# A change to a kernel

A Trainium2 kernel in raw Bass. Each change is traced through the code before it is run; then its result is given, and at the end why.

## The inputs

From the reference program:

~~~python
kernel_name = 'mk_macaron_d1_jaxref_r8_d56d55'
_drawn_inputs = setup_inputs
def setup_inputs(seed: int=0):
    np.random.seed(seed)
    _w = jnp.asarray
    def _L0_attn_setup():
        import jax, jax.numpy as jnp
        import numpy as np
        import math
        N_EMBD = 128
        N_HEAD = 16
        BLOCK_SIZE = 128
        B, T = (4, 128)
        key = jax.random.key(seed)
        ks = jax.random.split(key, 7)
        C = N_EMBD
        return {'x': jax.random.normal(ks[0], (B, T, C), dtype=jnp.float32), 'Wqk': jax.random.normal(ks[1], (C, 2 * C), dtype=jnp.float32) * 0.02, 'bqk': jnp.zeros((2 * C,), dtype=jnp.float32), 'Wgate': jax.random.normal(ks[2], (C, N_HEAD), dtype=jnp.float32) * 0.02, 'bgate': jnp.zeros((N_HEAD,), dtype=jnp.float32), 'Wproj': jax.random.normal(ks[3], (C, C), dtype=jnp.float32) * 0.02, 'bproj': jnp.zeros((C,), dtype=jnp.float32)}
    _L0_attn_in = _L0_attn_setup()
    def _L0_ffn_setup():
        import jax, jax.numpy as jnp
        import numpy as np
        B, T, D, E = (4, 128, 128, 8)
        HD = 4 * D
        key = jax.random.key(seed)
        k1, k2, k3, k4 = jax.random.split(key, 4)
        std = 0.5 * D ** (-0.5)
        bound = 3.0 ** 0.5 * std
        x = jax.random.normal(k1, (B, T, D), dtype=jnp.float32)
        router_w = jax.random.normal(k2, (E, D), dtype=jnp.float32) * 0.02
        expert_fc = jax.random.uniform(k3, (E, D, HD), dtype=jnp.float32, minval=-bound, maxval=bound)
        expert_proj = jax.random.normal(k4, (E, D, HD), dtype=jnp.float32) * 0.02
        return {'x': x, 'router_w': router_w, 'expert_fc': expert_fc, 'expert_proj': expert_proj}
    _L0_ffn_in = _L0_ffn_setup()
    _d = {'L0_attn_x': _L0_attn_in['x'], 'L0_attn_Wqk': _L0_attn_in['Wqk'], 'L0_attn_bqk': _L0_attn_in['bqk'], 'L0_attn_Wgate': _L0_attn_in['Wgate'], 'L0_attn_bgate': _L0_attn_in['bgate'], 'L0_attn_Wproj': _L0_attn_in['Wproj'], 'L0_attn_bproj': _L0_attn_in['bproj'], 'L0_ffn_router_w': _L0_ffn_in['router_w'], 'L0_ffn_expert_fc': _L0_ffn_in['expert_fc'], 'L0_ffn_expert_proj': _L0_ffn_in['expert_proj']}
    _x0 = _d['L0_attn_x']
    _d['L0_attn_x'] = jax.random.normal(jax.random.fold_in(jax.random.key(seed), 1), (8, 512, 128), dtype=_x0.dtype)
    del _x0
    return _d
def setup_inputs(seed=0):
    import zlib
    import numpy as np
    out = dict(_drawn_inputs(seed))
    spreads = {'L0_attn_bqk': (0.0, 0.8), 'L0_attn_bgate': (0.0, 0.8), 'L0_attn_bproj': (0.0, 0.1)}
    factors = {'L0_attn_Wqk': 8.0, 'L0_attn_Wgate': 8.0, 'L0_attn_Wproj': 8.0}
    for name, (base, spread) in spreads.items():
        noise = np.random.default_rng([zlib.crc32(name.encode()), seed]).standard_normal(out[name].shape)
        drawn = base * np.exp(spread * noise) if base else spread * noise
        out[name] = jnp.asarray(drawn.astype(out[name].dtype))
    for name, factor in factors.items():
        out[name] = (out[name] * factor).astype(out[name].dtype)
    return out
~~~

## The kernel

This version passes the check below. Parts that the changes do not touch are left out, as marked.

~~~python
import concourse.bass as bass
from concourse import mybir
from contextlib import ExitStack
B, T, C = 8, 512, 128
N_TILES = B * T // 128
N_HEADS, HEAD = 16, 8
WINDOWS = [max(4, 128 // 2 ** h) for h in range(N_HEADS)]
DENSE = 4
LIGHT = N_HEADS - DENSE
LC = LIGHT * HEAD
SHIFTS = 4
E, HID = 8, 512
KT = HID // 128
HALVES = 2
TH = N_TILES // HALVES
BH = B // HALVES
NBH = TH + E - 1
NB = HALVES * NBH
SCALE = HEAD ** -0.5
EPS = 1e-5
BIG = 1e30
NP = NB // 2
CROSS = NBH // 2
LQ, DK, LK, GL = 0, LC, LC + DENSE * HEAD, LC + C
QKG = LC + C + N_HEADS
UNITS = 7
GROUP = list(range(0, TH + 1, 2))
GROUPS, RG = len(GROUP) - 1, 2
FIRST = (slice(0, TH // 2), slice(TH // 2, TH))
OUT_BANK = (2, 6)
PAD = 8
PREV = [min(w, 128) for w in WINDOWS[:DENSE]]
SCORE_AT = []
for h in range(DENSE):
    SCORE_AT.append((h // 2, 0 if h % 2 == 0 else 128 + PREV[h - 1]))
BANK_COLS = [sum(128 + PREV[h] for h in (0, 1)), sum(128 + PREV[h] for h in (2, 3))]
CONST = {"ident": 128, "below": 128, "first_of_ties": E, "block_no": NBH, "full_blocks": TH,
# ... lines 38 to 42 left out
CONST_COLS = _at
SOON = CONST_AT["mask_first"][0]
def macaron(nc, x_in, w_qkg, b_qkg, w_q4, w_k4, b_q4, b_k4, w_proj, b_proj, w_router, w_fc, w_out, consts, out):
    f32, bf16, i32, u32 = mybir.dt.float32, mybir.dt.bfloat16, mybir.dt.int32, mybir.dt.uint32
    ALU, ACT, AX = mybir.AluOpType, mybir.ActivationFunctionType, mybir.AxisListType
    ds = bass.ds
    ctx = ExitStack()
    with ctx:
        def sb(name, shape, dt=f32):
            return ctx.enter_context(nc.sbuf_tensor(name, shape, dt))
        def sem(name):
            return ctx.enter_context(nc.semaphore(name))
        bank = [ctx.enter_context(nc.psum_tensor(f"bank{i}", [128, 512], f32)) for i in range(8)]
# ... lines 56 to 78 left out
        def const(name):
            a, b = CONST_AT[name]
            return cst[:, a:b]
# ... lines 82 to 88 left out
        before = sb("before", [128, E, TH])
# ... lines 90 to 127 left out
        P = sb("P", [128, 2, DENSE, 256])
        PT = sb("PT", [128, 2, DENSE, 2, 128])
# ... lines 130 to 139 left out
        rows_d = nc.dram_tensor("rows_d", [NB * 128, C], f32, kind="Internal")
        y_d = nc.dram_tensor("y_d", [NB * 128, C], f32, kind="Internal")
        k_d = nc.dram_tensor("k_d", [PAD + B * T, LC], f32, kind="Internal")
# ... lines 143 to 149 left out
        att_w_s = sem("attention_weights_loaded")
# ... lines 151 to 154 left out
        xres_s = sem("residual_updated")
        cent_s = sem("rows_centred")
        sq_s = sem("squares_ready")
        var_s = sem("squares_summed")
# ... lines 159 to 177 left out
        bias_s = sem("output_bias_added")
# ... lines 179 to 207 left out
        def span(h):
            return slice(h * TH, (h + 1) * TH)
        def probs_after(i, n):
            return 16 * i + 4 + 2 * n
        def batch(i):
            return slice(4 * i, 4 * i + 4)
        def len_of(tiles):
            return tiles.stop - tiles.start
        def runs(lo, hi, alone):
            cuts = sorted({lo, hi, *(c for a in alone for c in (a, a + 1) if lo <= c <= hi)})
            return list(zip(cuts, cuts[1:]))
        def ahead(i, n, k):
            i, n = i + (n + k) // UNITS, (n + k) % UNITS
            return (i, n) if i < B else None
        def unit(n):
            if n == 0:
                return 0, [(h, h * 128, 128) for h in range(DENSE)]
            t, k = (n + 1) // 2, (n - 1) % 2
            return t, [(h, SCORE_AT[h][1], 128 + PREV[h]) for h in (2 * k, 2 * k + 1)]
        block = ctx.enter_context(nc.Block())
        def normalise_batch(eng, i):
            eng.wait_ge(rstd_s, 6 if i >= BH else 4 + i // 2)
            if i:
                eng.wait_ge(a_px_s, i)
            eng.tensor_tensor(xb[:, :, :], xn[:, ds(i * 4, 4), :],
                              rstd[:, ds(i * 4, 4)].unsqueeze(2).to_broadcast([128, 4, C]), ALU.mult).then_inc(xb_s, 1)
        def light_products(eng, i, u):
            lq = qkg[:, u, :, LQ:LQ + LC]
            eng.wait_ge(ks_s[u], (i // 2 + 1) * 32 * SHIFTS)
            if i:
                eng.wait_ge(lsc_s, i)
            eng.tensor_tensor(prod4[:, :, :, :], ks4[:, u, :, :, :],
                              lq[:, :, 0:HEAD].unsqueeze(1).to_broadcast([128, SHIFTS, 4, HEAD]), ALU.mult)
            eng.tensor_tensor(prod[:, :, :, :], ks[:, u, :, :, :],
                              lq.unsqueeze(1).to_broadcast([128, SHIFTS, 4, LC]), ALU.mult).then_inc(lprod_s, 1)
        def light_parts(eng, i, u):
            eng.wait_ge(lp_s, i + 1)
            eng.tensor_tensor(part4[:, :, :, :].rearrange("p s t d -> p (s t) d"),
                              ks4[:, u, :, :, :].rearrange("p s t d -> p (s t) d"),
                              pl4[:, 0:SHIFTS, :, 0].rearrange("p s t -> p (s t)").unsqueeze(2).to_broadcast(
                                  [128, SHIFTS * 4, HEAD]), ALU.mult)
            eng.tensor_tensor(part[:, :, :, :].rearrange("p s t (h d) -> p (s t h) d", d=HEAD),
                              ks[:, u, :, :, :].rearrange("p s t (h d) -> p (s t h) d", d=HEAD),
                              pl4[:, SHIFTS:, :, :].rearrange("p s t h -> p (s t h)").unsqueeze(2).to_broadcast(
                                  [128, SHIFTS * 4 * LIGHT, HEAD]), ALU.mult).then_inc(lpart_s, 1)
        @block.sync
        def _(sp):
            for n, tiles in enumerate((*FIRST, span(1))):
                sp.dma_start(x[:, tiles, :], x_v[:, tiles, :]).then_inc(x_in_s[n], 16)
                if n == 0:
                    sp.dma_start(cst[:, 0:SOON], consts[:, 0:SOON]).then_inc(const_s, 16)
                    sp.dma_start(wr[:, :], w_router).then_inc(route_w_s, 16)
            sp.dma_start(cst[:, SOON:], consts[:, SOON:]).then_inc(late_const_s, 16)
            sp.wait_ge(cleared_s, 1)
            for h in range(HALVES):
                sp.dma_start(rows_d[h * NBH * 128:(h + 1) * NBH * 128, :].rearrange("(p n) c -> p n c", p=128),
                             yg[:, 0:NBH, :]).then_inc(zero_s, 16)
            sp.dma_start(k_d[0:PAD, :], yg[0:PAD, 0, 0:LC]).then_inc(zero_s, 16)
            sp.dma_start(fc[:, :, :], w_fc.rearrange("e d h -> d e h")).then_inc(ffn_w_s, 16)
            sp.dma_start(wo[:, :, :, :].rearrange("p e k d -> p (e k) d"),
                         w_out.rearrange("e (k p) d -> p (e k) d", p=128)).then_inc(ffn_w_s, 16)
            for dst, src in ((wqkg, w_qkg), (wq4, w_q4), (wk4, w_k4), (bq4, b_q4), (bk4, b_k4), (wproj, w_proj)):
                sp.dma_start(dst[:, :], src).then_inc(att_w_s, 16)
            sp.dma_start(bqkg[:, :], b_qkg.to_broadcast([128, QKG])).then_inc(att_w_s, 16)
            sp.dma_start(bproj[:, :], b_proj.to_broadcast([128, C])).then_inc(att_w_s, 16)
            def load(j):
                sp.dma_start(xs[:, :, :], rows_d[ds(j * 256, 256), :].rearrange("(u p) c -> p u c", p=128)
                             ).then_inc(ld_s, 16)
            def store(f, j, v):
                sp.wait_ge(y_s, 2 * j + (2 * NP * f + v + 1))
                sp.dma_start(y_d[ds(j * 256 + v * 128, 128), :], ys[:, v, :]).then_inc(st_s[v], 16)
            def ffn(f):
                scattered = 16 * TH * (f + 1)
                def step(j, first=False, last=False):
                    if not first:
                        store(f, j - 1, 1)
                    if not last:
                        sp.wait_ge(px_s, j + (NP * f + 2))
                        load(j + 2)
                    store(f, j, 0)
                sp.wait_ge(scat_s[0], scattered)
                load(0)
                sp.wait_ge(px_s, NP * f + 1)
                load(1)
                step(0, first=True)
                with sp.Fori(1, CROSS - 2) as j:
                    step(j)
                sp.wait_ge(scat_s[1], scattered)
                with sp.Fori(CROSS - 2, NP - 2) as j:
                    step(j)
                step(NP - 2, last=True)
                step(NP - 1, last=True)
                store(f, NP - 1, 1)
            def keys(i, u):
                sp.wait_ge(qkg_s, 2 * i + 2)
                sp.dma_start(k_d[ds(i * T + PAD, T), :].rearrange("(t p) c -> p t c", p=128),
                             qkg[:, u, :, LK:LK + LC]).then_inc(kw_s, 16)
                sp.wait_ge(kw_s, i * 16 + 16)
                for s in range(SHIFTS):
                    sp.dma_start(ks[:, u, s, :, :],
                                 k_d[ds(i * T + (PAD + s + 1 - SHIFTS), T), :].rearrange("(t p) c -> p t c", p=128)
                                 ).then_inc(ks_s[u], 16)
                for s in range(SHIFTS):
                    sp.dma_start(ks4[:, u, s, :, :],
                                 k_d[ds(i * T + (PAD + s + 1 - 2 * SHIFTS), T), 0:HEAD].rearrange(
                                     "(t p) c -> p t c", p=128)).then_inc(ks_s[u], 16)
            ffn(0)
            sp.wait_ge(zero_s, 48)
            for i in range(B):
                keys(i, i % 2)
            ffn(1)
            sp.wait_ge(xres_s, 5)
            sp.dma_start(out_v[:, span(0), :], x[:, span(0), :]).then_inc(out_s, 16)
            for i in range(BH, B):
                sp.wait_ge(xres_s, i - BH + 6)
                sp.dma_start(out_v[:, 4 * i:4 * i + 4, :], x[:, 4 * i:4 * i + 4, :]).then_inc(out_s, 16)
            sp.wait_ge(out_s, 16 * (1 + BH))
        @block.gpsimd
        def _(pool):
            pool.memset(yg[:, 0:NBH, :], 0.0).then_inc(cleared_s, 1)
            pool.memset(ones[:, :], 1.0).then_inc(cleared_s, 1)
            pool.memset(P[:, :, :, :], 0.0).then_inc(cleared_s, 1)
            pool.memset(sc[:, :, :, :], -BIG).then_inc(cleared_s, 1)
            def scatter(f, h):
                pool.wait_ge(slot_s, HALVES * f + h + 1)
                for t in range(h * TH, (h + 1) * TH):
                    pool.indirect_dma_start(
                        out=rows_d[:, :], out_offset=bass.IndirectOffsetOnAxis(ap=slot[:, t:t + 1].bitcast(u32), axis=0),
                        in_=xn[:, t, :], in_offset=None).then_inc(scat_s[h], 16)
            def gather(f, h):
                for v in range(2):
                    pool.wait_ge(st_s[v], 16 * (NP * f + (CROSS + 1 if h == 0 else NP)))
                for t in range(h * TH, (h + 1) * TH):
                    pool.indirect_dma_start(
                        out=yg[:, t, :], out_offset=None, in_=y_d[0:(h + 1) * NBH * 128, :],
                        in_offset=bass.IndirectOffsetOnAxis(ap=slot[:, t:t + 1].bitcast(u32), axis=0)
                    ).then_inc(gath_s[t // 4], 16)
            def squares(n, tiles):
                pool.wait_ge(cent_s, n + 1)
                pool.wait_ge(var_s, n)
                pool.tensor_tensor(sq[:, 0:len_of(tiles), :], xn[:, tiles, :], xn[:, tiles, :], ALU.mult).then_inc(sq_s, 1)
            def add_output_bias(h):
                pool.wait_ge(att_w_s, 16 * 8)
                pool.tensor_tensor(x[:, span(h), :], x[:, span(h), :],
                                   bproj[:, :].unsqueeze(1).to_broadcast([128, TH, C]), ALU.add).then_inc(bias_s, 1)
            def window(i):
                if i > 0:
                    light_products(pool, i, i % 2)
                if i + 2 < B:
                    normalise_batch(pool, i + 2)
                if i == 1:
                    squares(5, span(1))
                if i + 1 < B:
                    light_parts(pool, i, i % 2)
                if i == 1:
                    add_output_bias(1)
            pool.wait_ge(zero_s, 48)
            scatter(0, 0)
            scatter(0, 1)
            gather(0, 0)
            squares(3, FIRST[0])
            normalise_batch(pool, 0)
            gather(0, 1)
            squares(4, FIRST[1])
            add_output_bias(0)
            for i in range(B):
                window(i)
            scatter(1, 0)
            scatter(1, 1)
            gather(1, 0)
            gather(1, 1)
        @block.scalar
        def _(act):
            act.preload_act_table(ACT.Exp)
            def squares(n, tiles):
                act.wait_ge(cent_s, n + 1)
                if n:
                    act.wait_ge(var_s, n)
                act.activation(sq[:, 0:tiles.stop - tiles.start, :], xn[:, tiles, :], ACT.Square).then_inc(sq_s, 1)
            def route_copy(f, h, g, banks):
                m = (HALVES * f + h) * GROUPS + g
                w = 128 * (GROUP[g + 1] - GROUP[g])
                act.wait_ge(rt_px_s, m + 1)
                if m >= 2:
                    act.wait_ge(logit_s, m - 1)
                act.activation(rT[:, m % 2, 0:w], bank[banks[g % 2]][:, 0:w], ACT.Copy).then_inc(rt_T_s, 1)
            def copy_rows(f, j, v):
                if v == 0:
                    act.wait_ge(px_s, j + (NP * f + 1))
                act.activation(xT[:, v, :], bank[5][:, v * 128:(v + 1) * 128], ACT.Copy).then_inc(xT_s, 1)
            its_expert = [act.alloc_register(f"expert_of_block{v}") for v in range(2)]
            def load_expert(j, v):
                act.reg_load(its_expert[v], expert[0:1, ds(2 * j + v, 1)])
            def copy_weights(v):
                e = act.snap(its_expert[v], min_val=0, max_val=E - 1)
                act.activation(fcb[:, v, :], fc[:, ds(e, 1), :].rearrange("p e h -> p (e h)"), ACT.Copy)
            def squares_of(f, j, v):
                act.wait_ge(r_s, 2 * j + (2 * NP * f + v + 1))
                block_h = hT[:, v, :, :].rearrange("p k c -> p (k c)")
                act.activation(block_h, block_h, ACT.Square).then_inc(hT_s, 1)
            def ffn_step(f, j, left=2):
                if left == 0:
                    squares_of(f, j, 0)
                    squares_of(f, j, 1)
                    return
                act.wait_ge(h_s, 2 * j + (2 * NP * f + 1))
                copy_weights(0)
                squares_of(f, j, 0)
                load_expert(j + 1, 1)
                copy_rows(f, j + 1, 0)
                act.wait_ge(h_s, 2 * j + (2 * NP * f + 2))
                copy_weights(1)
                copy_rows(f, j + 1, 1)
                if left > 1:
                    load_expert(j + 2, 0)
                squares_of(f, j, 1)
            def ffn(f, work):
                for v in range(2):
                    load_expert(0, v)
                    copy_weights(v)
                    copy_rows(f, 0, v)
                load_expert(1, 0)
                for lo, hi in runs(0, NP - 2, work):
                    if hi > lo + 1:
                        with act.Fori(lo, hi) as j:
                            ffn_step(f, j)
                    else:
                        ffn_step(f, lo)
                ffn_step(f, NP - 2, left=1)
                for w in work.get(NP - 1, ()):
                    w()
                ffn_step(f, NP - 1, left=0)
            def copy_batch(i):
                act.wait_ge(a_px_s, i + 1)
                act.activation(xnT[:, i % 2, :], bank[6][:, :], ACT.Copy).then_inc(a_xT_s, 1)
            def copy_queries(i, heads):
                act.wait_ge(q_s, i + 1)
                for h in heads:
                    act.activation(qT[:, i % 2, h, :], bank[7][:, :], ACT.Identity, bias=bq4s[:, h:h + 1],
                                   scale=const("head_scale")[:, h:h + 1]).then_inc(qkT_s, 1)
            def copy_keys(i):
                act.wait_ge(k_s, i + 1)
                act.activation(kT[:, i % 2, :], bank[6][:, :], ACT.Identity, bias=bk4[:, 0:1]).then_inc(qkT_s, 1)
            def dense_probs(i, n):
                act.wait_ge(nmax_s, UNITS * i + n + 1)
                if n == 1 and i:
                    act.wait_ge(pt_s, UNITS * i)
                t, heads = unit(n)
                for h, a0, w in heads:
                    act.activation(P[:, t % 2, h, 256 - w:256], bank[(n + i) % 2][:, a0:a0 + w], ACT.Exp,
                                   bias=nmax[:, t, h:h + 1], accum_out=den[:, i % 2, t, h:h + 1]).then_inc(p_s, 1)
            def copy_probs(i, n):
                t = (n + 1) // 2
                act.wait_ge(pt_s, UNITS * i + n + 1)
                if 4 * i + t > 1:
                    act.wait_ge(pv_s, 4 * i + t - 1)
                if n == 0:
                    act.activation(PT[:, 0, :, 1, :], bank[3][:, :].rearrange("p (h q) -> p h q", h=DENSE),
                                   ACT.Copy).then_inc(ptc_s, 1)
                else:
                    k = (n - 1) % 2
                    act.activation(PT[:, t % 2, 2 * k:2 * k + 2, :, :].rearrange("p h a q -> p (h a q)"),
                                   bank[3][:, :], ACT.Copy).then_inc(ptc_s, 1)
            def light_probs(i):
                act.wait_ge(lsc_s, i + 1)
                act.activation(pl[:, :], scm[:, :], ACT.Exp, scale=SCALE).then_inc(lp_s, 1)
            def gates(i):
                act.wait_ge(gl_s, i + 1)
                act.activation(ge[:, i % 2, :, :], gl[:, :, :], ACT.Exp).then_inc(ge_s, 1)
            def copy_gated(i):
                act.wait_ge(gp_s, i + 1)
                act.activation(gT, bank[6][:, :], ACT.Copy).then_inc(gT_s, 1)
            def slot_of(i, n):
                nxt = ahead(i, n, 1)
                if nxt:
                    dense_probs(*nxt)
                copy_probs(i, n)
                if i + 1 < B:
                    if n == 0:
                        copy_batch(i + 1)
                    if n in (1, 2):
                        copy_queries(i + 1, (2 * n - 2, 2 * n - 1))
                    if n == 3:
                        copy_keys(i + 1)
                    if n == 6:
                        gates(i + 1)
                if n == (5 if i + 1 < B else 4):
                    light_probs(i)
                if n == 4 and i:
                    copy_gated(i - 1)
                if i >= 2 and n == 1:
                    squares(6 + i - 2, batch(i - 2))
                if i >= 3 and n < 2:
                    route_copy(1, (i - 3) // BH, (i - 3) % BH * 2 + n, (2, 2))
            squares(0, FIRST[0])
            squares(1, FIRST[1])
            for g in range(GROUPS):
                route_copy(0, 0, g, (6, 7))
            squares(2, span(1))
            for g in range(GROUPS):
                route_copy(0, 1, g, (6, 7))
            act.wait_ge(late_const_s, 16)
            act.activation(identb[:, :], ident, ACT.Copy).then_inc(masks_s, 1)
            a, b_ = CONST_AT["mask_first"][0], CONST_AT["mask_rest"][1]
            act.activation(maskb[:, :], cst[:, a:b_], ACT.Copy).then_inc(masks_s, 1)
            act.wait_ge(slot_s, 2)
            act.wait_ge(ffn_w_s, 32)
            act.wait_ge(att_w_s, 16 * 8)
            act.activation(bq4s[:, :], bq4[:, :], ACT.Copy, scale=SCALE).then_inc(bq_s, 1)
            ffn(0, {})
            copy_batch(0)
            act.wait_ge(bq_s, 1)
            copy_queries(0, range(DENSE))
            copy_keys(0)
            gates(0)
            dense_probs(0, 0)
            for i in range(B):
                for n in range(UNITS):
                    slot_of(i, n)
            for g in (2, 3):
                route_copy(1, 1, g, (2, 2))
            copy_gated(B - 1)
            squares(12, batch(B - 2))
            for g in (4, 5):
                route_copy(1, 1, g, (2, 2))
            squares(13, batch(B - 1))
            for g in (6, 7):
                route_copy(1, 1, g, (2, 2))
            ffn(1, {})
        @block.vector
        def _(dve):
            steps = [0]
            def step(ins):
                steps[0] += 1
                ins.then_inc(step_s, 1)
                dve.wait_ge(step_s, steps[0])
            def row_sums(tiles):
                step(nc.vector.tensor_reduce(rowsum[:, tiles], x[:, tiles, :], AX.X, ALU.add))
            def over_c(a, tiles):
                return a[:, tiles].unsqueeze(2).to_broadcast([128, tiles.stop - tiles.start, C])
            def centre(tiles, more=False):
                ins = nc.vector.scalar_tensor_tensor(xn[:, tiles, :], over_c(rowsum, tiles), -1.0 / C,
                                                     x[:, tiles, :], ALU.mult, ALU.add)
                if not more:
                    ins.then_inc(cent_s, 1)
            def sum_squares(n, tiles, at, more=False):
                dve.wait_ge(sq_s, n + 1)
                ins = nc.vector.tensor_reduce(var[:, tiles], sq[:, at:at + len_of(tiles), :], AX.X, ALU.add)
                if not more:
                    ins.then_inc(var_s, 1)
            def variance(n, tiles):
                sum_squares(n, tiles, 0)
            def root_guess(n, tiles):
                dve.wait_ge(var_s, n + 1)
                step(nc.vector.tensor_scalar(var[:, tiles], var[:, tiles], 1.0 / C, EPS, ALU.mult, ALU.add))
                step(nc.vector.tensor_scalar(rstd[:, tiles].bitcast(i32), var[:, tiles].bitcast(i32),
                                             -0.5, float(0x5f3759df), ALU.mult, ALU.add))
            def root_step(tiles, last=False):
                near = newton[:, 0:len_of(tiles)]
                step(nc.vector.tensor_tensor(near, rstd[:, tiles], rstd[:, tiles], ALU.mult))
                step(nc.vector.scalar_tensor_tensor(near, near, -0.5, var[:, tiles], ALU.mult, ALU.mult))
                root = nc.vector.scalar_tensor_tensor(rstd[:, tiles], near, 1.5, rstd[:, tiles], ALU.add, ALU.mult)
                if last:
                    root.then_inc(rstd_s, 1)
                else:
                    step(root)
            def spread(n, tiles):
                root_guess(n, tiles)
                for k in range(3):
                    root_step(tiles, last=k == 2)
            def normalise(n, tiles):
                dve.wait_ge(rstd_s, n + 1)
                nc.vector.tensor_tensor(xn[:, tiles, :], xn[:, tiles, :], over_c(rstd, tiles), ALU.mult).then_inc(norm_s, 1)
            def choose(f, h, b):
                n = HALVES * f + h
                logits = bank[b][:, 384:384 + TH * E].rearrange("p (t e) -> p t e", e=E)
                def along(ap):
                    return ap.unsqueeze(2).to_broadcast([128, TH, E])
                dve.wait_ge(logit_s, GROUPS * (n + 1))
                step(nc.vector.tensor_reduce(top[:, :], logits, AX.X, ALU.max))
                step(nc.vector.tensor_tensor(tied[:, :, :], logits, along(top[:, :]), ALU.is_equal))
                step(nc.vector.tensor_tensor(tied[:, :, :], tied[:, :, :],
                                             const("first_of_ties").unsqueeze(1).to_broadcast([128, TH, E]), ALU.mult))
                step(nc.vector.tensor_reduce(top2[:, :], tied[:, :, :], AX.X, ALU.max))
                nc.vector.tensor_tensor(hot[:, :, :], tied[:, :, :], along(top2[:, :]),
                                        ALU.is_equal).then_inc(hot_s, 1)
            def count_blocks(f, h, b):
                counts = bank[b][:, 128:128 + TH * E].rearrange("p (t e) -> p e t", e=E)
                flat = lambda a: a[:, :, :].rearrange("p e t -> p (e t)")
                dve.wait_ge(rank_s, HALVES * f + h + 1)
                step(nc.vector.tensor_copy(cnt[:, :, :], counts))
                step(nc.vector.tensor_tensor_scan(flat(upto), ones[:, :], flat(cnt), 0.0, ALU.mult, ALU.add))
                step(nc.vector.tensor_tensor(before[:, :, :], upto[:, :, :], cnt[:, :, :], ALU.subtract))
                step(nc.vector.tensor_tensor(n_tok[:, :], upto[:, :, TH - 1], before[:, :, 0], ALU.subtract))
                step(nc.vector.tensor_tensor(over[:, :, :], n_tok[:, :].unsqueeze(2).to_broadcast([128, E, TH]),
                                             const("full_blocks").unsqueeze(1).to_broadcast([128, E, TH]), ALU.is_gt))
                step(nc.vector.tensor_reduce(n_blk[:, :], over[:, :, :], AX.X, ALU.add))
                step(nc.vector.tensor_tensor_scan(blk_end[:, :], ones[:, 0:E], n_blk[:, :], 0.0, ALU.mult, ALU.add))
            def place_blocks(f, h):
                step(nc.vector.tensor_tensor(base[:, :], blk_end[:, :], n_blk[:, :], ALU.subtract))
                step(nc.vector.scalar_tensor_tensor(base[:, :], base[:, :], 128.0, before[:, :, 0],
                                                    ALU.mult, ALU.subtract))
                step(nc.vector.tensor_tensor(past[:, :, :], const("block_no")[0:1, :].unsqueeze(2).to_broadcast([1, NBH, E]),
                                             blk_end[0:1, :].unsqueeze(1).to_broadcast([1, NBH, E]), ALU.is_ge))
                step(nc.vector.tensor_reduce(expert_f[:, :], past[:, :, :], AX.X, ALU.add))
                step(nc.vector.tensor_scalar(expert[:, h * NBH:(h + 1) * NBH], expert_f[:, :], float(E - 1), None, ALU.min))
            def place_tokens(f, h, b):
                ranks = bank[b][:, 0:TH * E].rearrange("p (t e) -> p t e", e=E)
                step(nc.vector.tensor_tensor(place[:, :, :], before[:, :, :],
                                             base[:, :].unsqueeze(2).to_broadcast([128, E, TH]), ALU.add))
                step(nc.vector.tensor_tensor(slot_e[:, :, :], place[:, :, :].rearrange("p e t -> p t e"), ranks, ALU.add))
                step(nc.vector.tensor_tensor(slot_e[:, :, :], slot_e[:, :, :], hot[:, :, :], ALU.mult))
                step(nc.vector.tensor_reduce(slot_f[:, :], slot_e[:, :, :], AX.X, ALU.add))
                nc.vector.tensor_scalar(slot[:, span(h)], slot_f[:, :], float(h * NBH * 128), None,
                                        ALU.add).then_inc(slot_s, 1)
            def relu(f, j, v):
                dve.wait_ge(h_s, 2 * j + (2 * NP * f + v + 1))
                nc.vector.tensor_scalar(hT[:, v, :, :].rearrange("p k c -> p (k c)"), bank[v][:, :], 0.0, None,
                                        ALU.max).then_inc(r_s, 1)
            def copy_out(f, j, v, fresh=False):
                dve.wait_ge(py_s, 2 * j + (2 * NP * f + v + 1))
                if not fresh:
                    dve.wait_ge(st_s[v], (j + NP * f) * 16)
                nc.vector.tensor_copy(ys[:, v, :], bank[OUT_BANK[f] + v][:, 0:128]).then_inc(y_s, 1)
            def ffn_step(f, j, first=False, second=False, between=()):
                relu(f, j, 0)
                if not first:
                    copy_out(f, j - 1, 1, fresh=second and f == 0)
                for w in between:
                    w()
                relu(f, j, 1)
                copy_out(f, j, 0, fresh=first and f == 0)
            def ffn(f, work):
                for lo, hi in runs(0, NP, {0, 1, *work}):
                    if hi > lo + 1:
                        with dve.Fori(lo, hi) as j:
                            ffn_step(f, j)
                    else:
                        between, after = work.get(lo, ((), ()))
                        ffn_step(f, lo, lo == 0, lo == 1, between)
                        for w in after:
                            w()
                copy_out(f, NP - 1, 1)
            def residual(f, tiles, n):
                for g in range(tiles.start // 4, tiles.stop // 4):
                    dve.wait_ge(gath_s[g], 64 * (f + 1))
                nc.vector.scalar_tensor_tensor(x[:, tiles, :], yg[:, tiles, :], 0.5, x[:, tiles, :],
                                               ALU.mult, ALU.add).then_inc(xres_s, 1)
                dve.wait_ge(xres_s, n)
            def add_bias(i, k):
                dve.wait_ge(qkg_p_s, 2 * i + k + 1)
                nc.vector.tensor_tensor(qkg[:, i % 2, 2 * k:2 * k + 2, :],
                                        bank[5][:, 0:2 * QKG].rearrange("p (t c) -> p t c", t=2),
                                        bqkg[:, :].unsqueeze(1).to_broadcast([128, 2, QKG]), ALU.add).then_inc(qkg_s, 1)
            def dense_max(i, n):
                dve.wait_ge(s_s, UNITS * i + n + 1)
                t, heads = unit(n)
                s = bank[(n + i) % 2]
                if n == 0:
                    mx = nc.vector.tensor_reduce(nmax[:, 0, :], s[:, :].rearrange("p (h k) -> p h k", h=DENSE),
                                                 AX.X, ALU.max, negate=True)
                else:
                    for h, a0, w in heads:
                        mx = nc.vector.tensor_reduce(nmax[:, t, h:h + 1], s[:, a0:a0 + w], AX.X, ALU.max, negate=True)
                mx.then_inc(nmax_s, 1)
            def light_sums(i):
                dve.wait_ge(lprod_s, i + 1)
                nc.vector.tensor_reduce(sc[:, 0:SHIFTS, :, 0].rearrange("p s t -> p (s t)"),
                                        prod4[:, :, :, :].rearrange("p s t d -> p (s t) d"), AX.X, ALU.add)
                step(nc.vector.tensor_reduce(sc[:, SHIFTS:, :, :].rearrange("p s t h -> p (s t) h"),
                                             prod[:, :, :, :].rearrange("p s t (h d) -> p (s t) h d", d=HEAD),
                                             AX.X, ALU.add))
                step(nc.vector.tensor_tensor(sc[:, :, 0, :], sc[:, :, 0, :],
                                             const("light_mask").rearrange("p (s h) -> p s h", s=8), ALU.add))
            def light_scores(i):
                scm_s = scm[:, :].rearrange("p (s a) -> p s a", s=8)
                sc_s = sc[:, :, :, :].rearrange("p s t h -> p s (t h)")
                step(nc.vector.tensor_reduce(lmax[:, :], sc_s.rearrange("p s a -> p a s"), AX.X, ALU.max))
                nc.vector.tensor_tensor(scm_s, sc_s, lmax[:, :].unsqueeze(1).to_broadcast([128, 8, 4 * LIGHT]),
                                        ALU.subtract).then_inc(lsc_s, 1)
            def gate_logits(i):
                g = qkg[:, i % 2, :, GL:]
                dve.wait_ge(qkg_s, 2 * i + 2)
                if i:
                    dve.wait_ge(ge_s, i)
                step(nc.vector.tensor_reduce(gmax[:, :], g, AX.X, ALU.max))
                nc.vector.tensor_tensor(gl[:, :, :], g, gmax[:, :].unsqueeze(2).to_broadcast([128, 4, N_HEADS]),
                                        ALU.subtract).then_inc(gl_s, 1)
            def over_d(a):
                return a.unsqueeze(a.ndim).to_broadcast(list(a.shape) + [HEAD])
            def light_outputs(i):
                dve.wait_ge(lpart_s, i + 1)
                nc.vector.tensor_reduce(o4[:, :], part4[:, :, :, :].rearrange("p s t d -> p (t d) s"), AX.X, ALU.add)
                nc.vector.tensor_reduce(den[:, i % 2, :, DENSE:], pl4.rearrange("p s t h -> p t h s"), AX.X, ALU.add)
                step(nc.vector.tensor_reduce(osh[:, :, :].rearrange("p t c -> p (t c)"),
                                             part[:, :, :, :].rearrange("p s t c -> p (t c) s"), AX.X, ALU.add))
                step(nc.vector.tensor_tensor(osh[:, :, 0:HEAD], osh[:, :, 0:HEAD],
                                             o4[:, :].rearrange("p (t d) -> p t d", d=HEAD), ALU.add))
            def gate(i):
                u = i % 2
                dve.wait_ge(ge_s, i + 1)
                step(nc.vector.tensor_reduce(gsum[:, :], ge[:, u, :, :], AX.X, ALU.add))
                dve.wait_ge(p_s, probs_after(i, UNITS - 1))
                step(nc.vector.tensor_tensor(dg[:, :, :], den[:, u, :, :],
                                             gsum[:, :].unsqueeze(2).to_broadcast([128, 4, N_HEADS]), ALU.mult))
                step(nc.vector.reciprocal(rc[:, :, :], dg[:, :, :]))
                step(nc.vector.tensor_tensor(fac[:, :, :], ge[:, u, :, :], rc[:, :, :], ALU.mult))
                if i:
                    dve.wait_ge(gp_s, i)
                nc.vector.tensor_tensor(gated[:, :, DENSE * HEAD:].rearrange("p t (h d) -> p t h d", d=HEAD),
                                        osh[:, :, :].rearrange("p t (h d) -> p t h d", d=HEAD),
                                        over_d(fac[:, :, DENSE:]), ALU.mult)
                dve.wait_ge(pv_s, 4 * i + 4)
                nc.vector.tensor_tensor(gated[:, :, 0:DENSE * HEAD].rearrange("p t (h d) -> p t h d", d=HEAD),
                                        bank[4][:, 0:4 * DENSE * HEAD].rearrange("p (t h d) -> p t h d", t=4, d=HEAD),
                                        over_d(fac[:, :, 0:DENSE]), ALU.mult).then_inc(gated_s, 1)
            def attended(i):
                dve.wait_ge(proj_s, i + 1)
                dve.wait_ge(bias_s, i // BH + 1)
                nc.vector.tensor_tensor(x[:, ds(i * 4, 4), :], bank[7][:, :].rearrange("p (t c) -> p t c", t=4),
                                        x[:, ds(i * 4, 4), :], ALU.add).then_inc(att_s, 1)
            def half_attended(i):
                dve.wait_ge(att_s, i)
            besides = {
                (0, 2): lambda: light_products(nc.vector, 0, 0),
                (0, 5): lambda: residual(0, span(1), 4),
                (0, 6): lambda: row_sums(span(1)), (1, 0): lambda: centre(span(1)),
                (0, 3): lambda: variance(4, FIRST[1]), (0, 4): lambda: spread(4, FIRST[1]),
                (1, 3): lambda: variance(5, span(1)), (1, 5): lambda: spread(5, span(1)),
                (BH + 2, 3): lambda: choose(1, 0, 2),
                (BH + 2, 5): lambda: (count_blocks(1, 0, 2), place_blocks(1, 0)),
                (BH + 2, 6): lambda: place_tokens(1, 0, 2),
                (BH + 3, 5): lambda: (light_parts(nc.vector, B - 1, (B - 1) % 2), light_outputs(B - 1)),
            }
            def slot_of(i, n):
                nxt = ahead(i, n, 2)
                if nxt:
                    dense_max(*nxt)
                if i:
                    if n == 0:
                        light_outputs(i - 1)
                    if n == 1:
                        gate(i - 1)
                    if n == 6:
                        attended(i - 1)
                early = i + 1 == B
                if n == 3 - early:
                    light_sums(i)
                if i + 1 < B:
                    if n in (2, 4):
                        add_bias(i + 1, n // 2 - 1)
                    if n == 5:
                        gate_logits(i + 1)
                if n == 4 - early:
                    light_scores(i)
                if i >= 2:
                    if n == 0:
                        half_attended(i - 1)
                        row_sums(batch(i - 2))
                        centre(batch(i - 2))
                    if n == 2:
                        variance(6 + i - 2, batch(i - 2))
                    if n == 5:
                        spread(6 + i - 2, batch(i - 2))
                    if n == 6:
                        normalise(6 + i - 2, batch(i - 2))
                if (i, n) in besides:
                    besides[i, n]()
            dve.wait_ge(const_s, 16)
            dve.wait_ge(cleared_s, 4)
            dve.wait_ge(x_in_s[0], 16)
            row_sums(FIRST[0])
            centre(FIRST[0])
            dve.wait_ge(x_in_s[1], 16)
            row_sums(FIRST[1])
            variance(0, FIRST[0])
            centre(FIRST[1])
            spread(0, FIRST[0])
            normalise(0, FIRST[0])
            variance(1, FIRST[1])
            spread(1, FIRST[1])
            normalise(1, FIRST[1])
            dve.wait_ge(x_in_s[2], 16)
            row_sums(span(1))
            choose(0, 0, 4)
            centre(span(1))
            count_blocks(0, 0, 4)
            place_blocks(0, 0)
            place_tokens(0, 0, 4)
            variance(2, span(1))
            spread(2, span(1))
            normalise(2, span(1))
            choose(0, 1, 3)
            count_blocks(0, 1, 3)
            place_blocks(0, 1)
            place_tokens(0, 1, 3)
            first, second = batch(0), batch(1)
            ffn(0, {NP - 6: ([lambda: residual(0, first, 1)], [lambda: residual(0, second, 2)]),
                    NP - 5: ([lambda: row_sums(first)], [lambda: row_sums(second)]),
                    NP - 4: ([lambda: centre(first, more=True)], [lambda: centre(second)]),
                    NP - 3: ((), [lambda: sum_squares(3, first, 0, more=True)]),
                    NP - 2: ([lambda: sum_squares(3, second, 4)], [lambda: root_guess(3, FIRST[0])]),
                    NP - 1: ([lambda: root_step(FIRST[0])],
                             [lambda: root_step(FIRST[0]), lambda: root_step(FIRST[0], last=True)])})
            residual(0, FIRST[1], 3)
            row_sums(FIRST[1])
            centre(FIRST[1])
            dve.wait_ge(att_w_s, 16 * 8)
            dve.wait_ge(late_const_s, 16)
            add_bias(0, 0)
            normalise_batch(nc.vector, 1)
            add_bias(0, 1)
            gate_logits(0)
            dense_max(0, 0)
            dense_max(0, 1)
            for i in range(B):
                for n in range(UNITS):
                    slot_of(i, n)
            gate(B - 1)
            def normalise_last(i):
                half_attended(i + 1)
                row_sums(batch(i))
                centre(batch(i))
                variance(6 + i, batch(i))
                spread(6 + i, batch(i))
                normalise(6 + i, batch(i))
            normalise_last(B - 2)
            attended(B - 1)
            normalise_last(B - 1)
            choose(1, 1, 2)
            ffn(1, {0: ((), [lambda: count_blocks(1, 1, 2)]),
                    1: ([lambda: place_blocks(1, 1)], [lambda: place_tokens(1, 1, 2)]),
                    NP - 5: ((), [lambda: residual(1, span(0), 5)])})
            for i in range(BH, B):
                residual(1, batch(i), i - BH + 6)
        @block.tensor
        def _(pe):
            def route_turn(f, h, g, banks):
                m = (HALVES * f + h) * GROUPS + g
                pe.wait_ge(norm_s, 4 + (h * TH + GROUP[g]) // 4 if f else (3 if h else 1 + GROUP[g] // len_of(FIRST[0])))
                if (f, h, g) == (1, 1, 0):
                    pe.wait_ge(slot_s, 3)
                if m > 1:
                    pe.wait_ge(rt_T_s, m - (banks[0] != banks[1]))
                for k, t in enumerate(range(GROUP[g], GROUP[g + 1])):
                    mm = pe.transpose(bank[banks[g % 2]][:, k * 128:(k + 1) * 128], xn[:, h * TH + t, :], ident)
                mm.then_inc(rt_px_s, 1)
            def route_logits(f, h, g, b):
                m = (HALVES * f + h) * GROUPS + g
                pe.wait_ge(rt_T_s, m + 1)
                for k, t in enumerate(range(GROUP[g], GROUP[g + 1])):
                    mm = pe.matmul(bank[b][:, 384 + t * E:384 + t * E + E], rT[:, m % 2, k * 128:(k + 1) * 128], wr[:, :],
                                   start=True, stop=True)
                mm.then_inc(logit_s, 1)
            def route(f, h, groups, b):
                route_turn(f, h, groups[0], (6, 7))
                for g in groups:
                    if g + 1 in groups:
                        route_turn(f, h, g + 1, (6, 7))
                    route_logits(f, h, g, b)
            def rank(f, h, b):
                pe.wait_ge(hot_s, HALVES * f + h + 1)
                choice = hot[:, :, :].rearrange("p t e -> p (t e)")
                pe.matmul(bank[b][:, 0:128], const("below"), choice, start=True, stop=True)
                pe.matmul(bank[b][:, 128:256], ones[:, :], choice, start=True, stop=True).then_inc(rank_s, 1)
            def turn_rows(f, j):
                pe.wait_ge(ld_s, (j + (NP * f + 1)) * 16)
                for v in range(2):
                    mm = pe.transpose(bank[5][:, v * 128:(v + 1) * 128], xs[:, v, :], ident)
                mm.then_inc(px_s, 1)
            def first_products(f, j, v, first=False):
                if v == 0 or first:
                    pe.wait_ge(xT_s, 2 * j + (2 * NP * f + v + 1))
                for k in range(KT):
                    mm = pe.matmul(bank[v][:, k * 128:(k + 1) * 128], fcb[:, v, k * 128:(k + 1) * 128], xT[:, v, :],
                                   start=True, stop=True)
                mm.then_inc(h_s, 1)
            def second_products(f, j, v):
                e = pe.value_load(expert[0:1, ds(2 * j + v, 1)], min_val=0, max_val=E - 1)
                pe.wait_ge(hT_s, 2 * j + (2 * NP * f + v + 1))
                for k in range(KT):
                    mm = pe.matmul(bank[OUT_BANK[f] + v][:, 0:128], hT[:, v, k, :], wo[:, ds(e, 1), k, :],
                                   start=(k == 0), stop=(k == KT - 1))
                mm.then_inc(py_s, 1)
            def ffn_step(f, j, first=False, last=False):
                first_products(f, j, 0)
                if first:
                    pe.wait_ge(xT_s, 2 * NP * f + 2)
                else:
                    second_products(f, j - 1, 1)
                if not last:
                    turn_rows(f, j + 1)
                first_products(f, j, 1, first)
                second_products(f, j, 0)
# ... lines 902 to 917 left out
            def turn_batch(i):
                pe.wait_ge(xb_s, i + 1)
                if i >= 3:
                    pe.wait_ge(gT_s, i - 2)
                for t in range(4):
                    mm = pe.transpose(bank[6][:, t * 128:(t + 1) * 128], xb[:, t, :], ident)
                mm.then_inc(a_px_s, 1)
            def dense_queries(i):
                pe.wait_ge(a_xT_s, i + 1)
                if i >= 3:
                    pe.wait_ge(att_s, i - 2)
                pe.matmul(bank[7][:, :], wq4[:, :], xnT[:, i % 2, :], start=True, stop=True).then_inc(q_s, 1)
            def dense_keys(i):
                pe.matmul(bank[6][:, :], wk4[:, :], xnT[:, i % 2, :], start=True, stop=True).then_inc(k_s, 1)
            def project_tiles(i, k):
                if 2 * i + k:
                    pe.wait_ge(qkg_s, 2 * i + k)
                for v in range(2):
                    t = 2 * k + v
                    mm = pe.matmul(bank[5][:, v * QKG:(v + 1) * QKG], xnT[:, i % 2, t * 128:(t + 1) * 128], wqkg[:, :],
                                   start=True, stop=True)
                mm.then_inc(qkg_p_s, 1)
# ... lines 940 to 954 left out
            def turn_probs(i, n):
                pe.wait_ge(p_s, probs_after(i, n))
                if UNITS * i + n:
                    pe.wait_ge(ptc_s, UNITS * i + n)
                t, heads = unit(n)
                for c in range(4):
                    if n == 0:
                        src = P[:, 0, c, 128:256]
                    else:
                        src = P[:, t % 2, heads[c // 2][0], 128 * (c % 2):128 * (c % 2) + 128]
                    mm = pe.transpose(bank[3][:, c * 128:(c + 1) * 128], src, ident)
                mm.then_inc(pt_s, 1)
# ... lines 967 to 980 left out
            def turn_gated(i):
                pe.wait_ge(gated_s, i + 1)
                pe.wait_ge(qkT_s, (DENSE + 1) * min(i + 3, B))
                for t in range(4):
                    mm = pe.transpose(bank[6][:, t * 128:(t + 1) * 128], gated[:, t, :], ident)
                mm.then_inc(gp_s, 1)
            def project(i):
                pe.wait_ge(gT_s, i + 1)
                for t in range(4):
                    mm = pe.matmul(bank[7][:, t * 128:(t + 1) * 128], gT[:, t * 128:(t + 1) * 128], wproj[:, :],
                                   start=True, stop=True)
                mm.then_inc(proj_s, 1)
# ... lines 993 to 1047 left out
            def route_batch(g):
                for k in (g, g + 1):
                    route_turn(1, 1, k, (2, 2))
                    route_logits(1, 1, k, 2)
# ... lines 1052 to 1060 left out
def kernel(**inputs):
# ... lines 1062 to 1067 left out
    def spread_heads(w):
        z = np.zeros((w.shape[0], 32 - HEAD), w.dtype)
        return np.concatenate([p for h in range(DENSE) for p in (w[:, h * HEAD:(h + 1) * HEAD], z)], axis=1)
# ... lines 1071 to 1076 left out
    consts = {
# ... lines 1078 to 1081 left out
        "first_of_ties": np.tile(np.arange(E, 0, -1), (128, 1)),
        "block_no": np.tile(np.arange(NBH), (128, 1)),
        "full_blocks": np.tile(128 * np.arange(TH), (128, 1)),
# ... lines 1085 to 1103 left out
    args = [nc.dram_tensor(f"in_{n}", v.shape, mb.dt.from_np(v.dtype), kind="ExternalInput").ap() for n, v in arrays.items()]
    out = nc.dram_tensor("out_rows", (B, T, C), mb.dt.float32, kind="ExternalOutput").ap()
# ... lines 1106 to 1109 left out
~~~

## The check

Each version is built for the chip and then run in the instruction-level simulator with its race detector on. The run must end, and the outputs must be finite and agree with the reference within bounds. A version can fail by a data race, a semaphore race, a deadlock, NaN or inf, wrong values, a read of memory that it has not written, or a refusal by the build. The simulator fills memory that was never written with NaN and refuses most reads of bytes that still belong to an earlier tile.

## Change 1, to the kernel above

~~~diff
--- before.py
+++ after.py
@@ -368,7 +368,6 @@
             squares(3, FIRST[0])
             normalise_batch(pool, 0)
             gather(0, 1)
-            squares(4, FIRST[1])
             add_output_bias(0)
             for i in range(B):
                 window(i)
@@ -519,6 +518,7 @@
             act.wait_ge(bq_s, 1)
             copy_queries(0, range(DENSE))
             copy_keys(0)
+            squares(4, FIRST[1])
             gates(0)
             dense_probs(0, 0)
             for i in range(B):
@@ -732,7 +732,7 @@
                 (0, 2): lambda: light_products(nc.vector, 0, 0),
                 (0, 5): lambda: residual(0, span(1), 4),
                 (0, 6): lambda: row_sums(span(1)), (1, 0): lambda: centre(span(1)),
-                (0, 3): lambda: variance(4, FIRST[1]), (0, 4): lambda: spread(4, FIRST[1]),
+                (0, 0): lambda: variance(4, FIRST[1]), (0, 1): lambda: spread(4, FIRST[1]),
                 (1, 3): lambda: variance(5, span(1)), (1, 5): lambda: spread(5, span(1)),
                 (BH + 2, 3): lambda: choose(1, 0, 2),
                 (BH + 2, 5): lambda: (count_blocks(1, 0, 2), place_blocks(1, 0)),
~~~

### Trace

1. Hunks.
 - Pool stream: `squares(4, FIRST[1])` goes from between `gather(0, 1)` and `add_output_bias(0)`. Touches `xn`, `sq`, waits on `cent_s` and `var_s`, increment of `sq_s`.
 - ACT stream: the same call goes in after `copy_keys(0)`, before `gates(0)`, as an ACTIVATE Square.
 - DVE `besides`: `variance(4, FIRST[1])` moves from (0, 3) to (0, 0), `spread(4, FIRST[1])` from (0, 4) to (0, 1). Touches `sq`, `var`, `newton`, `rstd`, `var_s`, `rstd_s`.

2. Constants: B*T/128 = 32 tiles, TH = 16, FIRST = tiles 0:8 and 8:16, span(0) = 0:16. `cent_s`: 1, 2, 3 in the prologue, 4 from `centre(second)` in `ffn(0)`, 5 from `centre(FIRST[1])` after `ffn(0)`, 6 at (1, 0). `var_s`: 3 from the prologue, 4 from `sum_squares(3, second, 4)`, 5 from variance 4.

3. Can ACT's new call hang? It waits `cent_s` >= 5 and `var_s` >= 4. DVE gives both before `add_bias(0, 0)`, with the residual before them waiting only on `gath_s[2]` and `gath_s[3]`, filled by `gather(0, 0)`. ACT is at that point past `ffn(0)`, and `copy_batch(0)` needs `xb` from Pool's `normalise_batch(0)`, whose `rstd_s` >= 4 comes at NP - 1. None of these waits leads back to the new square.

4. Does `variance(4)` at (0, 0) wait on something behind itself? It needs `sq_s` >= 5, made by ACT before `gates(0)`. ACT's square needs only earlier DVE work. The printed waits show no cycle; PE's `scores` is left out, but ACT's square stands before any `dense_probs`.

5. Is `sq` reused safely, and does `sq_s` stay ordered? Fourth increment is Pool's; the fifth is ACT's after `var_s` >= 4, which DVE raises after `dve.wait_ge(sq_s, 4)`. Pool's sixth waits `var_s` >= 5. Each increment therefore follows the previous one's consumption. ACT reads SBUF and writes SBUF with Square, as in its other square calls.

6. Does spread at (0, 1) disturb `rstd_s`? `root_guess` waits `var_s` >= 5, raised by DVE one slot earlier, and the last root step makes `rstd_s` 5. `normalise_batch(pool, 2)` waits 4 + 1 = 5 for i = 2. The count still means the same thing.

7. Which waits left Pool with the removed call? `pool.wait_ge(cent_s, 5)` and `pool.wait_ge(var_s, 4)`. The next Pool compute is `add_output_bias(0)`: only `pool.wait_ge(att_w_s, 16 * 8)`, then `x[:, span(0), :]` is read and written with `bproj` added, tiles 0 to 15.

8. Who else uses x tiles 8:16 there? On DVE after `ffn(0)`: `residual(0, FIRST[1], 3)` reads and writes x[8:16], `row_sums(FIRST[1])` reads it, and `centre(FIRST[1])` reads it and then raises `cent_s` to 5. Before the change, that 5 was what held Pool's bias back until the last of those reads.

9. Does another Pool wait close this? Pool's remaining waits from `squares(3, FIRST[0])` on, in order: `cent_s` >= 4 and `var_s` >= 3 (squares 3), `rstd_s` >= 4 (`normalise_batch`), `st_s[v]` >= 16 * NP (`gather(0, 1)`), `att_w_s`. The latest, `st_s[1]`, follows `copy_out(0, NP - 1, 1)`, the end of DVE's `ffn(0)`. `residual(0, FIRST[1], 3)` comes after that copy in DVE's stream. Nothing Pool waits for lies after the residual, and DVE waits for no `bias_s` until `attended`, which is reached much later. The 16 gathers of `gather(0, 1)` carry completion increments that Pool itself does not await.

10. For tiles 0:8, is the order kept? `cent_s` >= 4 follows `centre(first)` and `centre(second)` on DVE, so those reads precede. The gap is tiles 8:16 alone. The Trainium skill's overview page says engines run in parallel and synchronise only through semaphores, unsynchronised access to one memory being a real hazard; Pool time spent issuing gathers is no order.

11. Weighing: the moved square and the earlier variance close. The bias addition on Pool and the residual, row sums and centring on DVE touch the same x bytes, with writes on both sides, and no semaphore path orders them in either direction. Wrong values (a lost update, or bias inside the normalised rows) would be the consequence on some schedules, but the unordered pair exists on every one. A data race on `x` is the forecast.

Verdict before the run: it fails with a data race (chance of passing: 4 in 100).

### Result

The version failed with a data race.

~~~text
RaceCondition: Single-core race (core 0)
READ(x) without proper synchronization with prior op WRITE(x) which is DVE instruction #201, but this READ is only synchronized with DVE instructions through #200.
Prior Instruction I-2066 : DVE TensorScalarPtr wait:S[outputs_gathered3]>=64 out=[dt.float32@x_set+1024:[[4096, 128], [1, 1024]]] in=[dt.float32@yg_set+1024:[[4096, 128], [1, 1024]], 0.5, dt.float32@x_set+1024:[[4096, 128], [1, 1024]]] op0=AluOpType.mult reverse0=False op1=AluOpType.add reverse1=False apply_transpose=False is_tensor_scalar_addr=False is_scalar_tensor_tensor=True is_tensor_tensor_scan=False negate_second_output=False  update:S[residual_updated]++1
Current Instruction I-605 :  PL TensorTensor wait:S[attention_weights_loaded]>=128 out=[dt.float32@x_set:[[4096, 128], [1, 2048]]] in=[dt.float32@x_set:[[4096, 128], [1, 2048]], dt.float32@bproj_set:[[128, 128], [0, 16], [1, 128]]] op=AluOpType.add  update:S[output_bias_added]++1
~~~

## Trying a fix

Steps 7 to 9 found this. Current I-605 is Pool's `add_output_bias(0)` on `x`; prior I-2066 is DVE's `residual(0, FIRST[1], 3)`, instruction #201, against synchronisation through #200. Pool needs the lost `cent_s` >= 5; `add_output_bias(1)` still follows `squares(5, span(1))` and its wait for 6.

~~~diff
--- before.py
+++ after.py
@@ -369,4 +369,5 @@
             normalise_batch(pool, 0)
             gather(0, 1)
+            pool.wait_ge(cent_s, 5)
             add_output_bias(0)
             for i in range(B):
~~~

The fifth `cent_s` increment comes from `centre(FIRST[1])`, after the residual and row sums, so the bias follows every earlier DVE access to those tiles. DVE reaches it with only `gather(0, 0)` from Pool, already issued, so no cycle arises. The sixth increment follows the fifth in DVE order. Square and spread stay where the change put them. A remaining risk is a second race hidden in the left-out PE lines, which seems small. Chance of passing: 93 in 100.

The patched version passed the check.

The pass confirms that the one wait closes the race, with the moved square and the earlier variance kept; the patched version was not run on a chip. This is a cure. It gives up the overlap of the bias with the residual, row sums and centring of tiles 8 to 15. The forecast's "only `gather(0, 0)` from Pool" is false: DVE also needs Pool's `squares(3, FIRST[0])`, for `sq_s` >= 4. That call too precedes the new wait, so no cycle arises.

## Why change 1 failed

Before the change, `pool.wait_ge(cent_s, n + 1)` inside `squares(4, FIRST[1])` protected the bias addition as well, though it was meant for `xn`. The rule that decides the case comes from the Trainium skill's overview: engines run in parallel, synchronise only through semaphores, and unsynchronised access to one memory is a real hazard. A chip could lose an update or mix the bias into the normalised rows; not run.

The trace in hindsight. The forecast of the trace was right, and steps 7 to 9 decided it. One detail is false. Step 3 says the residual is "waiting only on `gath_s[2]` and `gath_s[3]`"; `residual` also ends with `dve.wait_ge(xres_s, n)`, here 3, met by its own increment, so the conclusion stands. The patched version, which keeps the moved square and the earlier variance, settles the doubts of steps 3 to 6 in the simulator; step 4 touched the left-out `scores`.

To carry over. When a call is removed from an engine's stream or moved out of its place, list the semaphore waits it took along and check whether a later instruction on that engine relied on one of them, for the same buffer or another, here `x` behind a wait meant for `xn`.
